# A change to a kernel

A Trainium2 kernel in raw Bass. Each change is traced through the code before it is run; then its result is given, and at the end why.

## The inputs

From the reference program:

~~~python
kernel_name = 'mk_xattn_ffn_d1_seqx_r8_5c8827'
~~~

The reference program's inputs, by name, type and shape:

~~~text
x: float32 [1, 1024, 128]
ctx_1024: float32 [1, 6404, 128]
L0_xattn_w_cq: float32 [128]
L0_xattn_b_cq: float32 []
L0_xattn_w_c: float32 [128]
L0_xattn_b_c: float32 []
L0_xattn_w_q: float32 [128]
L0_xattn_b_q: float32 []
L0_xattn_W_l: float32 [128, 512]
L0_xattn_b_l: float32 [128]
L0_ffn_wr: float32 [128, 8]
L0_ffn_br: float32 [8]
L0_ffn_w1: float32 [8, 128, 512]
L0_ffn_b1: float32 [8, 512]
L0_ffn_w2: float32 [8, 512, 128]
L0_ffn_b2: float32 [8, 128]
~~~

## The kernel

This version passes the check below. Parts that the changes do not touch are left out, as marked.

~~~python
import concourse.bass as bass
from concourse import mybir
from contextlib import ExitStack
import math
F32 = mybir.dt.float32
F16 = mybir.dt.float16
I32 = mybir.dt.int32
ACT = mybir.ActivationFunctionType
ALU = mybir.AluOpType
AX = mybir.AxisListType
P = 128
def build(nc, x, ctxT, ctx, w3, b3, wlT, b_l, wr, br, w1, b1, w2, b2, out):
    N, D = x.shape
    Q = ctx.shape[0]
    E, _, F = w1.shape
    T = N // P
# ... lines 17 to 20 left out
    FC = F // P
    CH = 512
    NCH = -(-Q // CH)
    GR = 2 * CH
    NG = -(-Q // GR)
    TW = GR // P
    TAILP = QP - (NG - 1) * GR
    QE = Q - (NG - 1) * GR
    GS = 16.0
# ... lines 30 to 41 stand in the diff
    SLOTS = 8
    PARTS = 4
    BANKS = 3
    CHUNK = 256
    def cols(k, size):
        return k * size, min((k + 1) * size, Q)
# ... lines 48 to 50 left out
    with es:
        def sb(name, shape, dt=F32):
            return es.enter_context(nc.sbuf_tensor(name, shape, dt))
        def sem(name):
            return es.enter_context(nc.semaphore(name))
        c_sb = sb("c_sb", [P, T, D])
# ... lines 57 to 59 left out
        stageT = sb("stageT", [P, Q])
        w1p = sb("w1p", [P, 2, E * F], F16)
        w2p = sb("w2p", [P, 2, E * F], F16)
# ... lines 63 to 65 left out
        S = sb("S", [P, SLOTS, GR])
# ... lines 67 to 69 left out
        PT = sb("PT", [P, 2 * QT, P], F16)
        a_sb = sb("a_sb", [P, N])
        g32 = a_sb
        idf = sb("idf", [P, P])
        ones = sb("ones", [P, P])
# ... lines 75 to 97 left out
        eb = sb("eb", [P, T])
        es1 = sb("es1", [P, 1])
# ... lines 100 to 103 left out
        wrs = sb("wrs", [P, E])
        brs = sb("brs", [P, E])
        stageN = PT[:, :, :].rearrange("p j c -> p (j c)").bitcast(F32)
        x_re = stageT[:, XRE:XRE + N].rearrange("p (t d) -> p t d", d=D)
        b12 = stageT[:, XRE + N:XRE + N + (F + D) // 2].bitcast(F16)
        pick = stageT[:, E * F:E * F + E * P // 2].bitcast(F16).rearrange("p (e w) -> p e w", w=P)
        empty = stageT[:, E * F + E * P // 2:E * F + E * P // 2 + ROW]
        before = sb("before", [P, P], F16)
        ones16 = sb("ones16", [P, P], F16)
# ... lines 113 to 119 stand in the diff
        aT, caT = qTh[:, 0:2 * N].bitcast(F32), qTh[:, 2 * N:4 * N].bitcast(F32)
        pay = qTl[:, 0:2 * T * ROW].bitcast(F32).rearrange("p (t w) -> p t w", w=ROW)
        at = [0]
        late = S[:, 3:SLOTS, :].rearrange("p s w -> p (s w)")
        def carve(n, dt=F32):
            at[0] += n
# ... lines 126 to 150 stand in the diff
        psS = [es.enter_context(nc.psum_tensor(f"psS{i}", [P, GR], F32)) for i in range(BANKS)]
        psX = es.enter_context(nc.psum_tensor("psX", [P, CH], F32))
        psO = es.enter_context(nc.psum_tensor("psO", [P, CH], F32))
        psA = [psO, psX]
# ... lines 155 to 199 left out
        eb_ready = sem("eb_ready")
        q2c_in_psum = sem("q2c_in_psum")
# ... lines 202 to 205 left out
        x2n_ready = sem("x2n_ready")
        x2T_in_psum = sem("x2T_in_psum")
        x2T_ready = sem("x2T_ready")
        router_in_psum = sem("router_in_psum")
        chosen_ready = sem("chosen_ready")
        ranks_in_psum = sem("ranks_in_psum")
        dve_chain = sem("dve_chain")
        route_consts = sem("route_consts")
# ... lines 214 to 218 left out
        slots_emptied = sem("slots_emptied")
        tokens_ready = sem("tokens_ready")
        experts_ready = sem("experts_ready")
        pos_ready = sem("pos_ready")
        rows_sent = sem("rows_sent")
        rows_landed = [sem(f"rows_landed{g}") for g in range(len(BATCHES))]
        xT_in_psum = sem("xT_in_psum")
        xT_high = sem("xT_high")
        xT_low = sem("xT_low")
        h_in_psum = sem("h_in_psum")
        h_high = sem("h_high")
        h_full = sem("h_full")
        h_low = sem("h_low")
        y_in_psum = sem("y_in_psum")
# ... lines 233 to 243 stand in the diff
        aT_psum = [psS[2][:, 0:CH], psS[2][:, CH:GR], psS[2][:, CH:GR], psO[:, 0:P]]
# ... lines 245 to 259 stand in the diff
            if pool_low(t, e):
                eng.wait_ge(low_pool_done, lows(t, e, True))
            else:
                eng.wait_ge(low_done, lows(t, e, False))
        def slot(t, e):
            return S[:, (t * (NG - 1) + e) % SLOTS, :] if e < NG - 1 else Send[:, t % 2, :]
        def bank(u, n):
            return psS[(u * NG + n) % BANKS]
# ... lines 268 to 273 left out
        def _(sp):
            sp.dma_start(x_sb[:, :, :], x.rearrange("(t p) d -> p t d", p=P)).then_inc(x_landed, 16)
            for n in range(NG):
                a, b = cols(n, GR)
                sp.dma_start(stageT[:, a:b], ctxT[:, a:b]).then_inc(qT_landed[n], 16)
# ... lines 279 to 286 left out
            sp.dma_start(wrs[:, :], wr).then_inc(late_landed, 16)
            sp.dma_start(wl[:, :, :], wlT.rearrange("(k p) o -> p k o", p=P)).then_inc(late_landed, 16)
# ... lines 289 to 292 left out
            sp.wait_ge(qTl_ready, len(DVE_LOW))
            sp.wait_ge(qTl_pool_ready, len(POOL_LOW))
            for k in range(H):
                sp.dma_start(stageT[:, k * WC:(k + 1) * WC].rearrange("p (e k d) -> p e k d", k=FC, d=D),
                             w2[k * n:(k + 1) * n].rearrange("e (k p) d -> p e k d", p=P)).then_inc(w_landed[H + k], 16)
            sp.dma_start(x_re, x.rearrange("(t p) d -> p t d", p=P)).then_inc(x_re_landed, 16)
            for r in (0, 32):
                sp.dma_start(b12f[r:r + E, 0:F], b1).then_inc(b12_landed, 16)
                sp.dma_start(b12f[r:r + E, F:F + D], b2).then_inc(b12_landed, 16)
            def transpose(t, e):
                wait_low(sp, t, e)
                if t > 0:
                    sp.wait_ge(pv_done, (t - 1) * NG + e + 1)
                else:
                    sp.wait_ge(qn_ready, e + 1)
                src, _, _, dst = piece(t, e)
                sp.dma_start_transpose(dst, src).then_inc(pT_landed[e], 16)
# ... lines 310 to 323 stand in the diff
            nc.gpsimd.memset(ones[:, :], 1.0).then_inc(consts_ready, 1)
            pool.wait_ge(consts_ready, 2)
            nc.gpsimd.affine_select(out=idf[:, :], in_=idf[:, :], compare_op=ALU.not_equal, fill=1.0, base=0,
                                    pattern=[[-1, P]], channel_multiplier=1).then_inc(consts_ready, 1)
            nc.gpsimd.memset(stageN[:, QF * D:QT * D], 0.0).then_inc(tail_zeroed, 1)
            nc.gpsimd.memset(Ptail[:, :, :], 0.0).then_inc(consts_ready, 1)
            for n in POOL_LOW:
                pool.wait_ge(qTh_ready, n + 1)
                for a in range(n * GR, (n + 1) * GR, CHUNK):
                    r = slice(a, a + CHUNK)
                    last = nc.gpsimd.tensor_tensor(qTl[:, r], stageT[:, r], qTh[:, r], ALU.subtract)
                last.then_inc(qTl_pool_ready, 1)
            for n in range(NG):
                pool.wait_ge(qnh_ready, n + 1)
                src, j0, j1 = ctx_rows(n)
                for j in range(j0, j1, 2):
                    k = min(j + 2, j1)
                    last = nc.gpsimd.tensor_tensor(qn[:, j:k, 1, :], src[:, j - j0:k - j0, :], qn[:, j:k, 0, :],
                                                   ALU.subtract)
                last.then_inc(qn_ready, 1)
            pool.wait_ge(late_gh_ready, 1)
            nc.gpsimd.tensor_tensor(gl[:, CH:N], g32[:, CH:N], gh[:, CH:N], ALU.subtract).then_inc(late_gl_ready, 1)
            step = [0]
            def then(ins):
                step[0] += 1
                ins.then_inc(route_consts, 1)
                pool.wait_ge(route_consts, step[0])
            def numbers(dst, n, pattern, base=0):
# ... lines 352 to 358 stand in the diff
                                         pattern=[[1, E], [-1, E]], channel_multiplier=0))
            then(nc.gpsimd.memset(ones16[:, :], 1.0))
            then(nc.gpsimd.affine_select(out=before[:, :], in_=ones16[:, :], compare_op=ALU.is_gt, fill=0.0, base=0,
                                         pattern=[[1, P]], channel_multiplier=-1))
            then(nc.gpsimd.iota(token[:, :], pattern=[[P, T]], base=0, channel_multiplier=1))
            def low_piece(t, e):
                pool.wait_ge(high_done, t * NG + e + 1)
                _, hi, lo, _ = piece(t, e)
                for a in range(0, GR, CHUNK):
                    r = slice(a, a + CHUNK)
                    last = nc.gpsimd.tensor_tensor(lo[:, r], slot(t, e)[:, r], hi[:, r], ALU.subtract)
                last.then_inc(low_pool_done, 1)
# ... lines 371 to 374 left out
            nc.gpsimd.tensor_tensor(b12[32:32 + E, :], b12f[32:32 + E, :], b12t[32:32 + E, :],
                                    ALU.subtract).then_inc(b12_ready, 1)
            pool.wait_ge(b12_ready, 1)
            nc.gpsimd.memset(empty[:, :], 0.0).then_inc(empty_ready, 1)
# ... lines 379 to 385 left out
            def split(n):
                parts, raw, at = (w1p, w1raw, n * WC) if n < H else (w2p, stageT, (n - H) * WC)
                src = raw[:, at:at + WC]
                pool.wait_ge(w_landed[n], 16)
                if n == H:
                    pool.wait_ge(w_low, H)
                for a in range(0, WC, CHUNK):
                    last = nc.gpsimd.tensor_copy(parts[:, 0, at + a:at + a + CHUNK], src[:, a:a + CHUNK])
                last.then_inc(w_high, 1)
                pool.wait_ge(w_high, n + 1)
                for a in range(0, WC, CHUNK):
                    last = nc.gpsimd.tensor_tensor(parts[:, 1, at + a:at + a + CHUNK], src[:, a:a + CHUNK],
                                                   parts[:, 0, at + a:at + a + CHUNK], ALU.subtract)
                last.then_inc(w_low, 1)
            low_piece(1, 3)
            pool.wait_ge(x_re_landed, 16)
            pool.wait_ge(late_landed, 16 * NLATE)
# ... lines 403 to 423 stand in the diff
                                        oob_is_err=False).then_inc(y_landed, 16)
            pool.wait_ge(y_landed, 16 * NB)
        @block.scalar
        def _(act):
            act.dma_start(vecs[:, 0:3], w3).then_inc(small_landed, 16)
            act.dma_start(b3s[:, :], b3.rearrange("(p o) -> p o", o=1)).then_inc(small_landed, 16)
            def deviation(n, t0, t1):
                act.wait_ge(var_ready, n)
                nc.scalar.activation(sc1[:, t0:t1], sc2[:, t0:t1], ACT.Sqrt).then_inc(sqrt_ready, 1)
# ... lines 433 to 435 left out
            for n in range(NG):
# ... lines 437 to 440 left out
                nc.scalar.copy(qTh[:, a:b], stageT[:, a:b]).then_inc(qTh_ready, 1)
# ... lines 442 to 455 left out
            nc.scalar.copy(gh[:, CH:N], g32[:, CH:N]).then_inc(late_gh_ready, 1)
# ... lines 457 to 461 left out
            def high(t, e):
# ... lines 463 to 470 left out
                _, hi, _, _ = piece(t, e)
                nc.scalar.copy(hi, slot(t, e)).then_inc(high_done, 1)
            for t in range(T):
# ... lines 474 to 488 stand in the diff
                nc.scalar.copy(xTp[:, 0, s0:s1, :], psXT[g % 2][:, 0:(s1 - s0) * P].rearrange("p (b w) -> p b w", w=P))\
                    .then_inc(xT_high, 1)
            def hidden(b):
                i = b % RING
                act.wait_ge(h_in_psum, b + 1)
                if b >= RING:
                    act.wait_ge(y_in_psum, b - RING + 1)
# ... lines 496 to 505 stand in the diff
        def _(dve):
            chain = [0]
            def link(ins):
                chain[0] += 1
                ins.then_inc(dve_chain, 1)
                dve.wait_ge(dve_chain, chain[0])
            norms = [0]
            def statistics(src, t0, t1):
                for t in range(t0, t1):
                    last = nc.vector.bn_stats(out=st[:, t, :], in_=src[:, t, :])
                link(last)
                for t in range(t0, t1):
                    last = nc.vector.bn_aggr(out=mv[:, t, :], in_=st[:, t, :])
                link(last)
            def normalise(src, dst, t0, t1, done):
                r = slice(t0, t1)
                nc.vector.tensor_scalar(sc2[:, r], mv[:, r, 1], EPS, None, ALU.add).then_inc(var_ready, 1)
                norms[0] += 1
                dve.wait_ge(sqrt_ready, norms[0])
                link(nc.vector.reciprocal(rstd[:, r], sc1[:, r]))
                link(nc.vector.tensor_tensor(sc1[:, r], rstd[:, r], rstd[:, r], ALU.mult))
                link(nc.vector.tensor_tensor(sc1[:, r], sc1[:, r], sc2[:, r], ALU.mult))
                link(nc.vector.tensor_scalar(sc1[:, r], sc1[:, r], -0.5, 1.5, ALU.mult, ALU.add))
                link(nc.vector.tensor_tensor(rstd[:, r], rstd[:, r], sc1[:, r], ALU.mult))
                for t in range(t0, t1):
                    nc.vector.tensor_scalar(dst[:, t, :], src[:, t, :], mv[:, t, 0:1], rstd[:, t:t + 1],
                                            ALU.subtract, ALU.mult).then_inc(done, 1)
# ... lines 533 to 570 left out
            def low(t, e):
                if pool_low(t, e):
                    return
                dve.wait_ge(high_done, t * NG + e + 1)
                _, hi, lo, _ = piece(t, e)
                nc.vector.tensor_tensor(lo, slot(t, e), hi, ALU.subtract).then_inc(low_done, 1)
            def attended(t):
                acc = psA[t % 2]
                nc.vector.tensor_reduce(out=Ls[:, :], in_=Lp[:, t * NG:(t + 1) * NG], axis=AX.X,
                                        op=ALU.add).then_inc(o_small, 1)
                dve.wait_ge(o_small, 3 * t + 1)
                nc.vector.reciprocal(Li[:, :], Ls[:, :]).then_inc(o_small, 1)
                dve.wait_ge(o_small, 3 * t + 2)
                dve.wait_ge(pv_done, (t + 1) * NG)
                nc.vector.tensor_scalar(otmp[:, :], acc[:, 0:D], Li[:, :], None, ALU.mult).then_inc(o_small, 1)
                dve.wait_ge(o_small, 3 * t + 3)
                nc.vector.scalar_tensor_tensor(out=a_sb[:, t * D:(t + 1) * D], in0=acc[:, D:2 * D],
                                               scalar=Li[:, :], in1=otmp[:, :], op0=ALU.mult,
                                               op1=ALU.add).then_inc(o_out, 1)
# ... lines 590 to 596 left out
            for u in range(1, T):
# ... lines 598 to 606 left out
                if u == 1:
                    dve.wait_ge(row_term_in_psum, 1)
                    nc.vector.tensor_copy(row_term[:, :], psX[:, 0:T]).then_inc(row_term_ready, 1)
            low(T - 2, NG - 1)
            def transposed(g):
                t0, t1 = TURNS[g]
# ... lines 613 to 615 left out
                link(nc.vector.tensor_copy(aT[:, a:b], aT_psum[g][:, 0:b - a]))
                nc.vector.tensor_tensor(caT[:, a:b], aT[:, a:b], cT[:, a:b], ALU.mult).then_inc(caT_ready, 1)
            def residual(g):
                dve.wait_ge(x_re_ready, 1)
                t0, t1 = GROUPS[g]
                dve.wait_ge(z_in_psum, g + 1)
                dve.wait_ge(scores_in_psum, T * NG)
# ... lines 623 to 698 stand in the diff
                s0, s1 = BATCHES[g]
                dve.wait_ge(xT_high, g + 1)
                nc.vector.tensor_tensor(xTp[:, 1, s0:s1, :],
                                        psXT[g % 2][:, 0:(s1 - s0) * P].rearrange("p (b w) -> p b w", w=P),
                                        xTp[:, 0, s0:s1, :], ALU.subtract).then_inc(xT_low, 1)
            def hidden_low(b):
                i = b % RING
                dve.wait_ge(h_full, b + 1)
# ... lines 707 to 731 stand in the diff
            def turn_c(h):
                for t in range(h * H, (h + 1) * H):
                    pe.wait_ge(c_ready, t + 1)
                    last = nc.tensor.transpose(cT_psum[h][:, (t - h * H) * P:(t - h * H + 1) * P], c_sb[:, t, :],
                                               idf[:, :])
                last.then_inc(cT_in_psum, 1)
            turn_c(0)
            def scores(u, c):
                a, b = cols(c, CH)
# ... lines 741 to 743 left out
                dst = bank(u, n)[:, (c % 2) * CH:(c % 2) * CH + b - a]
# ... lines 745 to 747 left out
                last = nc.tensor.matmul(dst, g_l, qTh[:, a:b], start=False, stop=True)
                if c % 2 == 1 or c == NCH - 1:
                    last.then_inc(scores_in_psum, 1)
# ... lines 751 to 794 left out
            def turn_a(g):
                t0, t1 = TURNS[g]
                pe.wait_ge(o_out, t1)
                if g == 2:
                    pe.wait_ge(caT_ready, 2)
                for t in range(t0, t1):
                    last = nc.tensor.transpose(aT_psum[g][:, (t - t0) * P:(t - t0 + 1) * P],
                                               a_sb[:, t * D:(t + 1) * D], idf[:, :])
                last.then_inc(aT_in_psum, 1)
            def linear_a(g):
                t0, t1 = TURNS[g]
# ... lines 806 to 809 left out
                for t in range(t0, t1):
                    k = t // H if t < T - 1 else 2
                    dst = z_psum[k][:, (t - GROUPS[k][0]) * D:(t - GROUPS[k][0] + 1) * D]
                    r = slice(t * P, (t + 1) * P)
                    nc.tensor.matmul(dst, aT[:, r], wl[:, 1, :], start=(t == GROUPS[k][0]), stop=False,
                                     skip_group_check=True)
                    nc.tensor.matmul(dst, caT[:, r], wl[:, 2, :], start=False, stop=False, skip_group_check=True)
            def linear_c(g):
                t0, t1 = GROUPS[g]
                pe.wait_ge(wc2_ready, 1)
                for t in range(t0, t1):
# ... lines 821 to 944 stand in the diff
    import concourse.bacc as _bacc
    from concourse import mybir as _mybir
    from concourse.bass_utils import run_bass_kernel_spmd as _run
    a = {k: _np.asarray(v) for k, v in inputs.items()}
    arrays = {
# ... lines 950 to 952 left out
        "in_w3": _np.stack([a["L0_xattn_w_cq"], a["L0_xattn_w_q"], a["L0_xattn_w_c"]], axis=1),
# ... lines 954 to 971 left out
~~~

## The check

Each version is built for the chip and then run in the instruction-level simulator with its race detector on. The run must end, and the outputs must be finite and agree with the reference within bounds. A version can fail by a data race, a semaphore race, a deadlock, NaN or inf, wrong values, a read of memory that it has not written, or a refusal by the build. The simulator fills memory that was never written with NaN and refuses most reads of bytes that still belong to an earlier tile.

## Change 1, to the kernel above

~~~diff
--- before.py
+++ after.py
@@ -30,12 +30,15 @@
     LIFT = 14 * math.log(2.0)
     EPS = 1e-5
     WC = E * F // (T // 2)
-    NB = T + E - 1
+    TA = T - 1
+    NB = TA + E - 1
+    NBLK = E + NB
     ROUTE_CONSTS = 17
     NSMALL, NLATE = 2, 4
     ROW = 2 * D + 1
     NOWHERE = 1 << 20
     RING = 3
+    FILLS = -(-NB // RING)
     BATCHES = ((0, 3), (3, 7), (7, 11), (11, NB))
     XRE = E * F + (F + D) + (F + D) // 2
     AHEAD = 5
@@ -113,7 +116,7 @@
         iota_e = sb("iota_e", [P, E])
         ints = sb("ints", [P, NB * E], I32)
         w1raw = w2p[:, :, :].rearrange("p a n -> p (a n)").bitcast(F32)
-        kedge = sb("kedge", [P, E, T])
+        kedge = sb("kedge", [P, E, TA])
         slot_no = sb("slot_no", [P, NB, E])
         tri = sb("tri", [P, E, E])
         token = sb("token", [P, T], I32)
@@ -126,25 +129,28 @@
             got = late[:, at[0] - n:at[0]]
             return got.bitcast(dt) if dt != F32 else got
         rows = carve(NB * ROW).rearrange("p (b w) -> p b w", w=ROW)
-        more = carve(E * T).rearrange("p (a b) -> p a b", b=T)
-        rank = carve(T * E).rearrange("p (a b) -> p a b", b=E)
+        more = carve(E * TA).rearrange("p (a b) -> p a b", b=TA)
+        below = carve(E * E).rearrange("p (a b) -> p a b", b=E)
+        rank = carve(TA * E).rearrange("p (a b) -> p a b", b=E)
         rsc = carve(T * E).rearrange("p (a b) -> p a b", b=E)
         cand = carve(T * E).rearrange("p (a b) -> p a b", b=E)
+        mask = carve(E)
         past = carve(NB * E).rearrange("p (a b) -> p a b", b=E)
-        oneh = carve(T * E // 2, F16).rearrange("p (a b) -> p a b", b=E)
+        oneh = carve(TA * E // 2, F16).rearrange("p (a b) -> p a b", b=E)
         nblk, sblk, eblk = carve(E), carve(E), carve(E)
-        posf, rmx, bexpf = carve(T), carve(T), carve(NB)
-        pos, bexp = carve(T, I32), carve(NB, I32)
+        posf, rmx, bexpf = carve(TA), carve(T), carve(NB)
+        pos, bexp = carve(TA, I32), carve(NB, I32)
         parts_ring = Phl[:, :, :, :].rearrange("p r a w -> p (r a w)")
         hp = parts_ring[:, 0:RING * 2 * F].rearrange("p (r a f) -> p r a f", r=RING, a=2)
         x2n = pay[:, :, 0:D]
         x1 = pay[:, :, D:2 * D]
         x2T = S[:, 0, :]
         hf = parts_ring[:, RING * 2 * F:RING * 4 * F].bitcast(F32).rearrange("p (r f) -> p r f", f=F)
-        xTp = S[:, 1:3, :].rearrange("p r w -> p (r w)")[:, 0:NB * P].bitcast(F16)\
+        xTp = S[:, 1:3, :].rearrange("p r w -> p (r w)")[:, 0:(NB + 1) * P].bitcast(F16)\
             .rearrange("p (a b w) -> p a b w", a=2, w=P)
         yf = stageT[:, 0:NB * D].rearrange("p (b d) -> p b d", d=D)
         yt = stageT[:, NB * D:(NB + RING) * D].rearrange("p (r d) -> p r d", d=D)
+        y7 = stageT[:, (NB + RING) * D:(NB + RING + E) * D].rearrange("p (e d) -> p e d", d=D)
         x_sb = S[:, SLOTS - 1, :].rearrange("p (t d) -> p t d", d=D)
         b12f = stageT[0:40, E * F:E * F + F + D]
         b12t = stageT[0:40, E * F + F + D:E * F + F + D + (F + D) // 2].bitcast(F16)
@@ -233,11 +239,19 @@
         y_part = sem("y_part")
         y_ready = sem("y_ready")
         y_landed = sem("y_landed")
+        x7T_in_psum = sem("x7T_in_psum")
+        x7T_ready = sem("x7T_ready")
+        x7T_high = sem("x7T_high")
+        x7T_low = sem("x7T_low")
+        router7_in_psum = sem("router7_in_psum")
+        mask_ready = sem("mask_ready")
+        out7_landed = sem("out7_landed")
         xs = nc.dram_tensor("rows_by_expert", [NB * P, ROW], F32).ap()
         block = es.enter_context(nc.Block())
         psH = [psS[i][:, 0:CH] for i in range(RING)]
         psY = [psS[i][:, CH:CH + 2 * D] for i in range(RING)]
         psXT = [psX, psO]
+        X_TURN = [E - 1, E + 1] + [E + s0 - 3 for s0, _ in BATCHES[2:]]
         H = T // 2
         GROUPS = ((0, H), (H, T - 1), (T - 1, T))
         TURNS = ((0, H), (H, T - 2), (T - 2, T - 1), (T - 1, T))
@@ -245,15 +259,16 @@
         z_psum = [psS[0][:, 0:CH], psS[1][:, 0:CH], psO[:, P:P + D]]
         x2T_psum = [psS[2][:, 0:CH], psS[2][:, CH:GR]]
         cT_psum = [psO, psX]
-        router_psum = psS[0][:, CH:CH + T * E]
-        rank_psum, count_psum = psS[0][:, 0:T * E], psS[1][:, 0:E]
+        router_psum = psS[0][:, CH:CH + TA * E]
+        rank_psum, count_psum = psS[0][:, 0:TA * E], psS[1][:, 0:E]
+        x7T_psum, router7_psum = psO[:, 2 * P:3 * P], psX[:, 0:E]
         POOL_LOW = (0, 2, 5)
         DVE_LOW = [n for n in range(NG) if n not in POOL_LOW]
         def ctx_rows(n):
             j0, j1 = n * 8, min(n * 8 + 8, QT)
             return stageN[:, j0 * D:j1 * D].rearrange("p (j d) -> p j d", d=D), j0, j1
         def pool_low(t, e):
-            return e == 3 and 0 < t < T - 1
+            return e == 3 and 0 < t < T - 1 or e in (1, 4) and t == T - 1
         def lows(t, e, mine):
             return sum(pool_low(u, n) == mine for u in range(t + 1) for n in range(NG) if (u, n) <= (t, e))
         def wait_low(eng, t, e):
@@ -310,14 +325,19 @@
             for t in range(T):
                 for e in range(NG):
                     transpose(t, e)
-                    if e == 5 and 1 <= t <= NB // RING:
+                    if e == 5 and 1 <= t <= FILLS:
                         sp.wait_ge(empty_ready, 2)
-                        sp.dma_start(xs[(t - 1) * RING * P:t * RING * P, :].rearrange("(k p) w -> p k w", p=P),
-                                     empty[:, :].unsqueeze(1).broadcast_to([P, RING, ROW])).then_inc(slots_emptied, 16)
-            sp.wait_ge(rows_sent, 16 * T)
+                        k0, k1 = (t - 1) * RING, min(t * RING, NB)
+                        sp.dma_start(xs[k0 * P:k1 * P, :].rearrange("(k p) w -> p k w", p=P),
+                                     empty[:, :].unsqueeze(1).broadcast_to([P, k1 - k0, ROW]))\
+                            .then_inc(slots_emptied, 16)
+            sp.wait_ge(rows_sent, 16 * TA)
             for g, (s0, s1) in enumerate(BATCHES):
                 sp.dma_start(rows[:, s0:s1, :],
                              xs[s0 * P:s1 * P, :].rearrange("(b p) w -> p b w", p=P)).then_inc(rows_landed[g], 16)
+            sp.wait_ge(y_ready, E)
+            sp.dma_start(out[TA * P:N, :], y7[:, E - 1, :]).then_inc(out7_landed, 16)
+            sp.wait_ge(out7_landed, 16)
         @block.gpsimd
         def _(pool):
             nc.gpsimd.memset(idf[:, :], 0.0).then_inc(consts_ready, 1)
@@ -352,7 +372,7 @@
                 then(nc.gpsimd.iota(ints[:, 0:n], pattern=pattern, base=base, channel_multiplier=0))
                 then(nc.gpsimd.tensor_copy(dst, ints[:, 0:n]))
             numbers(iota_e[:, :], E, [[1, E]])
-            numbers(kedge[:, :, :].rearrange("p e k -> p (e k)"), E * T, [[0, E], [P, T]])
+            numbers(kedge[:, :, :].rearrange("p e k -> p (e k)"), E * TA, [[0, E], [P, TA]])
             numbers(slot_no[:, :, :].rearrange("p b e -> p (b e)"), NB * E, [[P, NB], [0, E]])
             then(nc.gpsimd.memset(tri[:, :, :], float(P)))
             then(nc.gpsimd.affine_select(out=tri[:, :, :], in_=tri[:, :, :], compare_op=ALU.is_gt, fill=0.0, base=0,
@@ -403,21 +423,24 @@
             nc.gpsimd.tensor_tensor(x_re, x_re, blr[:, :].unsqueeze(1).broadcast_to([P, T, D]),
                                     ALU.add).then_inc(x_re_ready, 1)
             split(0)
+            splits = {2: (1,), 3: (2, 3), 4: (4,), 5: (5, 6), 6: (7,)}
             for t in range(2, T - 1):
                 low_piece(t, 3)
-                split(t - 1)
-            split(T - 2)
-            split(T - 1)
-            pool.wait_ge(x2n_ready, T)
-            nc.gpsimd.tensor_copy(pay[:, :, 2 * D:ROW].bitcast(I32), token[:, :].unsqueeze(2)).then_inc(tokens_ready, 1)
+                for n in splits[t]:
+                    split(n)
+            low_piece(T - 1, 1)
+            low_piece(T - 1, 4)
+            pool.wait_ge(x2n_ready, TA)
+            nc.gpsimd.tensor_copy(pay[:, 0:TA, 2 * D:ROW].bitcast(I32),
+                                  token[:, 0:TA].unsqueeze(2)).then_inc(tokens_ready, 1)
             pool.wait_ge(tokens_ready, 1)
-            pool.wait_ge(slots_emptied, 16 * (NB // RING))
+            pool.wait_ge(slots_emptied, 16 * FILLS)
             pool.wait_ge(pos_ready, 1)
-            for t in range(T):
+            for t in range(TA):
                 pool.indirect_dma_start(out=xs, out_offset=bass.IndirectOffsetOnAxis(ap=pos[:, t:t + 1], axis=0),
                                         in_=pay[:, t, :], in_offset=None).then_inc(rows_sent, 16)
             for b in range(NB):
-                pool.wait_ge(y_ready, b + 1)
+                pool.wait_ge(y_ready, E + b + 1)
                 pool.indirect_dma_start(out=out, out_offset=bass.IndirectOffsetOnAxis(
                                             ap=rows[:, b, 2 * D:ROW].bitcast(I32), axis=0),
                                         in_=yf[:, b, :], in_offset=None, bounds_check=N - 1,
@@ -474,15 +497,21 @@
                 for e in range(NG):
                     exp_piece(t, e)
                     high(t, e)
-                    if t == T - 1 and e == 2:
+                    if t == T - 1 and e == 1:
                         act.wait_ge(nM_ready, 1)
                         nc.scalar.activation(eb[:, :], Mrow[:, :], ACT.Exp, bias=nM[:, :],
                                              accum_out=es1[:, :]).then_inc(eb_ready, 1)
             act.wait_ge(eb_ready, 1)
             nc.scalar.activation(warm[:, 1:2], es1[:, :], ACT.Sqrt)
-            deviation(3, 0, H)
-            deviation(4, H, T)
+            deviation(3, 0, TA)
+            for g, (a, b) in enumerate(((0, H), (H, TA))):
+                act.wait_ge(x2T_in_psum, g + 1)
+                nc.scalar.copy(x2T[:, a * P:b * P], x2T_psum[g][:, 0:(b - a) * P]).then_inc(x2T_ready, 1)
+            deviation(4, TA, T)
             nc.scalar.activation(warm[:, 2:3], es1[:, :], ACT.Gelu)
+            act.wait_ge(x7T_in_psum, 1)
+            nc.scalar.copy(xTp[:, 0, NB, :], x7T_psum).then_inc(x7T_high, 1)
+            nc.scalar.copy(x2T[:, TA * P:N], x7T_psum).then_inc(x7T_ready, 1)
             def x_high(g):
                 s0, s1 = BATCHES[g]
                 act.wait_ge(xT_in_psum, g + 1)
@@ -496,10 +525,9 @@
                     act.wait_ge(h_low, b - RING + 1)
                 nc.scalar.activation(hp[:, i, 0, :], psH[i], ACT.Gelu).then_inc(h_high, 1)
                 nc.scalar.activation(hf[:, i, :], psH[i], ACT.Gelu).then_inc(h_full, 1)
-            x_high(0)
-            for b in range(NB):
+            for b in range(NBLK):
                 for g, (s0, _) in enumerate(BATCHES):
-                    if g and b == max(s0 - 3, 0):
+                    if b == X_TURN[g]:
                         x_high(g)
                 hidden(b)
         @block.vector
@@ -623,76 +651,75 @@
                 link(nc.vector.tensor_tensor(x1[:, t0:t1, :],
                                              z_psum[g][:, 0:(t1 - t0) * D].rearrange("p (t d) -> p t d", d=D),
                                              x_re[:, t0:t1, :], ALU.add))
-            def router_operand(h):
-                dve.wait_ge(x2T_in_psum, h + 1)
-                nc.vector.tensor_copy(x2T[:, h * H * P:(h + 1) * H * P], x2T_psum[h][:, :]).then_inc(x2T_ready, 1)
-            attended(T - 3)
             dve.wait_ge(max_parts, T)
             dve.wait_ge(row_term_ready, 1)
             link(nc.vector.tensor_tensor(Mrow[:, :], mx[:, :], row_term[:, :], ALU.add))
             nc.vector.tensor_reduce(out=m1[:, :], in_=Mrow[:, :], axis=AX.X, op=ALU.max).then_inc(m1_ready, 1)
+            attended(T - 3)
             low(T - 1, 0)
             dve.wait_ge(m1T_in_psum, 1)
             nc.vector.tensor_reduce(out=m2[:, :], in_=psS[1][0:1, 0:P], axis=AX.X, op=ALU.max).then_inc(m2_ready, 1)
             transposed(0)
-            low(T - 1, 1)
             dve.wait_ge(top_in_psum, 1)
             nc.vector.tensor_scalar(nM[:, :], psS[0][:, CH:CH + 1], -1.0, None, ALU.mult).then_inc(nM_ready, 1)
+            low(T - 1, 2)
             transposed(1)
-            low(T - 1, 2)
+            attended(T - 2)
             low(T - 1, 3)
-            attended(T - 2)
-            low(T - 1, 4)
             dve.wait_ge(q2c_in_psum, 1)
             link(nc.vector.reciprocal(Bi[:, :], psS[1][:, CH:CH + 1]))
             link(nc.vector.tensor_tensor(q2c[:, :], psS[0][:, CH:CH + 1], Bi[:, :], ALU.mult))
             dve.wait_ge(late_landed, 16 * NLATE)
             nc.vector.scalar_tensor_tensor(out=wc2[:, :], in0=wl[:, 3, :], scalar=q2c[:, :], in1=wl[:, 0, :],
                                            op0=ALU.mult, op1=ALU.add).then_inc(wc2_ready, 1)
-            low(T - 1, 5)
             transposed(2)
-            low(T - 1, 6)
             residual(0)
             statistics(x1, 0, H)
-            normalise(x1, x2n, 0, H, x2n_ready)
+            low(T - 1, 5)
+            low(T - 1, 6)
             residual(1)
-            statistics(x1, H, T - 1)
+            statistics(x1, H, TA)
+            normalise(x1, x2n, 0, TA, x2n_ready)
             attended(T - 1)
             transposed(3)
-            router_operand(0)
+            iob = iota_e[:, :].unsqueeze(1)
+            def best(logits, t0, t1):
+                n, r = t1 - t0, slice(t0, t1)
+                io = iob.broadcast_to([P, n, E])
+                link(nc.vector.tensor_tensor(rsc[:, r, :], logits.rearrange("p (t e) -> p t e", e=E),
+                                             brs[:, :].unsqueeze(1).broadcast_to([P, n, E]), ALU.add))
+                link(nc.vector.tensor_reduce(out=rmx[:, r], in_=rsc[:, r, :], axis=AX.X, op=ALU.max))
+                link(nc.vector.tensor_tensor(cand[:, r, :], rsc[:, r, :],
+                                             rmx[:, r].unsqueeze(2).broadcast_to([P, n, E]), ALU.is_lt))
+                link(nc.vector.scalar_tensor_tensor(out=cand[:, r, :], in0=cand[:, r, :], scalar=float(E), in1=io,
+                                                    op0=ALU.mult, op1=ALU.add))
+                link(nc.vector.tensor_reduce(out=rmx[:, r], in_=cand[:, r, :], axis=AX.X, op=ALU.min))
+                return io, rmx[:, r].unsqueeze(2).broadcast_to([P, n, E])
+            dve.wait_ge(route_consts, ROUTE_CONSTS)
+            dve.wait_ge(router_in_psum, 1)
+            io, first = best(router_psum, 0, TA)
+            nc.vector.tensor_tensor(oneh[:, :, :], io, first, ALU.is_equal).then_inc(chosen_ready, 1)
             residual(2)
-            statistics(x1, T - 1, T)
-            normalise(x1, x2n, H, T, x2n_ready)
-            router_operand(1)
-            dve.wait_ge(router_in_psum, 1)
-            link(nc.vector.tensor_tensor(rsc[:, :, :], router_psum.rearrange("p (t e) -> p t e", e=E),
-                                         brs[:, :].unsqueeze(1).broadcast_to([P, T, E]), ALU.add))
-            link(nc.vector.tensor_reduce(out=rmx[:, :], in_=rsc[:, :, :], axis=AX.X, op=ALU.max))
-            link(nc.vector.tensor_tensor(cand[:, :, :], rsc[:, :, :],
-                                         rmx[:, :].unsqueeze(2).broadcast_to([P, T, E]), ALU.is_lt))
-            dve.wait_ge(route_consts, ROUTE_CONSTS)
-            iob = iota_e[:, :].unsqueeze(1).broadcast_to([P, T, E])
-            link(nc.vector.scalar_tensor_tensor(out=cand[:, :, :], in0=cand[:, :, :], scalar=float(E), in1=iob,
-                                                op0=ALU.mult, op1=ALU.add))
-            link(nc.vector.tensor_reduce(out=rmx[:, :], in_=cand[:, :, :], axis=AX.X, op=ALU.min))
-            nc.vector.tensor_tensor(oneh[:, :, :], iob, rmx[:, :].unsqueeze(2).broadcast_to([P, T, E]),
-                                    ALU.is_equal).then_inc(chosen_ready, 1)
+            statistics(x1, TA, T)
             dve.wait_ge(ranks_in_psum, 1)
-            link(nc.vector.tensor_tensor(more[:, :, :], count_psum.unsqueeze(2).broadcast_to([P, E, T]),
+            link(nc.vector.tensor_tensor(more[:, :, :], count_psum.unsqueeze(2).broadcast_to([P, E, TA]),
                                          kedge[:, :, :], ALU.is_gt))
             link(nc.vector.tensor_reduce(out=nblk[:, :], in_=more[:, :, :], axis=AX.X, op=ALU.add))
-            link(nc.vector.tensor_tensor(more[:, :, :], tri[:, :, :],
+            link(nc.vector.tensor_tensor(below[:, :, :], tri[:, :, :],
                                          nblk[:, :].unsqueeze(1).broadcast_to([P, E, E]), ALU.mult))
-            link(nc.vector.tensor_reduce(out=sblk[:, :], in_=more[:, :, :], axis=AX.X, op=ALU.add))
+            link(nc.vector.tensor_reduce(out=sblk[:, :], in_=below[:, :, :], axis=AX.X, op=ALU.add))
             link(nc.vector.tensor_tensor(rank[:, :, :], rank_psum.rearrange("p (t e) -> p t e", e=E),
-                                         sblk[:, :].unsqueeze(1).broadcast_to([P, T, E]), ALU.add))
+                                         sblk[:, :].unsqueeze(1).broadcast_to([P, TA, E]), ALU.add))
             link(nc.vector.tensor_tensor(rank[:, :, :], rank[:, :, :], oneh[:, :, :], ALU.mult))
             link(nc.vector.tensor_reduce(out=posf[:, :], in_=rank[:, :, :], axis=AX.X, op=ALU.add))
             nc.vector.tensor_copy(pos[:, :], posf[:, :]).then_inc(pos_ready, 1)
+            normalise(x1, x2n, TA, T, x2n_ready)
             link(nc.vector.scalar_tensor_tensor(out=eblk[:, :], in0=nblk[:, :], scalar=float(P), in1=sblk[:, :],
                                                 op0=ALU.mult, op1=ALU.add))
             link(nc.vector.tensor_tensor(past[:, :, :], eblk[:, :].unsqueeze(1).broadcast_to([P, NB, E]),
                                          slot_no[:, :, :], ALU.is_le))
+            dve.wait_ge(x7T_high, 1)
+            nc.vector.tensor_tensor(xTp[:, 1, NB, :], x7T_psum, xTp[:, 0, NB, :], ALU.subtract).then_inc(x7T_low, 1)
             link(nc.vector.tensor_reduce(out=bexpf[:, :], in_=past[:, :, :], axis=AX.X, op=ALU.add))
             nc.vector.tensor_scalar(bexp[:, :], bexpf[:, :], float(E - 1), None, ALU.min).then_inc(experts_ready, 1)
             def x_low(g):
@@ -707,25 +734,39 @@
                 nc.vector.tensor_tensor(hp[:, i, 1, :], hf[:, i, :], hp[:, i, 0, :], ALU.subtract).then_inc(h_low, 1)
             def finish_half(b):
                 dve.wait_ge(y_in_psum, b + 1)
-                nc.vector.tensor_tensor(yt[:, b % RING, :], psY[b % RING][:, D:2 * D], rows[:, b, D:2 * D],
-                                        ALU.add).then_inc(y_part, 1)
+                half, t = psY[b % RING][:, D:2 * D], yt[:, b % RING, :]
+                if b >= E:
+                    nc.vector.tensor_tensor(t, half, rows[:, b - E, D:2 * D], ALU.add).then_inc(y_part, 1)
+                    return
+                dve.wait_ge(mask_ready, 1)
+                dve.wait_ge(y_ready, b)
+                nc.vector.scalar_tensor_tensor(out=t, in0=half, scalar=mask[:, b:b + 1],
+                                               in1=x1[:, TA, :] if b == 0 else y7[:, b - 1, :],
+                                               op0=ALU.mult, op1=ALU.add).then_inc(y_part, 1)
             def finish(b):
                 dve.wait_ge(y_in_psum, b + 1)
                 dve.wait_ge(y_part, b + 1)
-                nc.vector.tensor_tensor(yf[:, b, :], psY[b % RING][:, 0:D], yt[:, b % RING, :],
-                                        ALU.add).then_inc(y_ready, 1)
-            x_low(0)
-            for b in range(NB):
+                half, t = psY[b % RING][:, 0:D], yt[:, b % RING, :]
+                if b >= E:
+                    nc.vector.tensor_tensor(yf[:, b - E, :], half, t, ALU.add).then_inc(y_ready, 1)
+                    return
+                nc.vector.scalar_tensor_tensor(out=y7[:, b, :], in0=half, scalar=mask[:, b:b + 1], in1=t,
+                                               op0=ALU.mult, op1=ALU.add).then_inc(y_ready, 1)
+            for b in range(NBLK):
                 for g, (s0, _) in enumerate(BATCHES):
-                    if g and b == max(s0 - 3, 0):
+                    if b == X_TURN[g]:
                         x_low(g)
                 if b >= 1:
                     finish_half(b - 1)
                 hidden_low(b)
                 if b >= 1:
                     finish(b - 1)
-            finish_half(NB - 1)
-            finish(NB - 1)
+                if b == 0:
+                    dve.wait_ge(router7_in_psum, 1)
+                    io, first = best(router7_psum, TA, T)
+                    nc.vector.tensor_tensor(mask[:, :].unsqueeze(1), io, first, ALU.is_equal).then_inc(mask_ready, 1)
+            finish_half(NBLK - 1)
+            finish(NBLK - 1)
         @block.tensor
         def _(pe):
             pe.wait_ge(consts_ready, 3)
@@ -821,124 +862,143 @@
                     last = nc.tensor.matmul(z_psum[g][:, (t - t0) * D:(t - t0 + 1) * D], cT[:, t * P:(t + 1) * P],
                                             wc2[:, :], start=False, stop=(t == t1 - 1), skip_group_check=True)
                 last.then_inc(z_in_psum, 1)
-            def turn_x2(h):
-                pe.wait_ge(x2n_ready, (h + 1) * H)
-                for t in range(h * H, (h + 1) * H):
-                    last = nc.tensor.transpose(x2T_psum[h][:, (t - h * H) * P:(t - h * H + 1) * P], x2n[:, t, :],
-                                               idf[:, :])
-                last.then_inc(x2T_in_psum, 1)
-            def router(h):
-                pe.wait_ge(x2T_ready, h + 1)
-                for t in range(h * H, (h + 1) * H):
-                    last = nc.tensor.matmul(router_psum[:, t * E:(t + 1) * E], x2T[:, t * P:(t + 1) * P], wrs[:, :],
-                                            start=True, stop=True)
-                if h == 1:
-                    last.then_inc(router_in_psum, 1)
+            def turn_x2():
+                pe.wait_ge(x2n_ready, TA)
+                for g, (t0, t1) in enumerate(((0, H), (H, TA))):
+                    for t in range(t0, t1):
+                        last = nc.tensor.transpose(x2T_psum[g][:, (t - t0) * P:(t - t0 + 1) * P], x2n[:, t, :],
+                                                   idf[:, :])
+                    last.then_inc(x2T_in_psum, 1)
+            def router():
+                for g, (t0, t1) in enumerate(((0, H), (H, TA))):
+                    pe.wait_ge(x2T_ready, g + 1)
+                    for t in range(t0, t1):
+                        last = nc.tensor.matmul(router_psum[:, t * E:(t + 1) * E], x2T[:, t * P:(t + 1) * P],
+                                                wrs[:, :], start=True, stop=True)
+                last.then_inc(router_in_psum, 1)
+            def mean_context():
+                pe.wait_ge(eb_ready, 1)
+                for t in range(T):
+                    nc.tensor.matmul(psS[0][:, CH:CH + 1], c_sb[:, t, :], eb[:, t:t + 1],
+                                     start=(t == 0), stop=(t == T - 1))
+                nc.tensor.matmul(psS[1][:, CH:CH + 1], ones[:, :], es1[:, :], start=True, stop=True)\
+                    .then_inc(q2c_in_psum, 1)
+            weighted(T - 2, 2)
             pe.wait_ge(scores_out, T * NG)
             turn_a(0)
-            turn_a(1)
             pe.wait_ge(m1_ready, 1)
             nc.tensor.transpose(psS[1][0:1, 0:P], m1[:, :], idf[:, :]).then_inc(m1T_in_psum, 1)
-            weighted(T - 2, 2)
             weighted(T - 2, 3)
+            turn_a(1)
             pe.wait_ge(m2_ready, 1)
             nc.tensor.matmul(psS[0][:, CH:CH + 1], ones[0:1, :], m2[:, :], start=True, stop=True)\
                 .then_inc(top_in_psum, 1)
             weighted(T - 2, 4)
+            weighted(T - 2, 5)
             linear_a(0)
-            weighted(T - 2, 5)
+            weighted(T - 2, 6)
+            mean_context()
             linear_a(1)
-            weighted(T - 2, 6)
-            pe.wait_ge(eb_ready, 1)
-            for t in range(T):
-                nc.tensor.matmul(psS[0][:, CH:CH + 1], c_sb[:, t, :], eb[:, t:t + 1], start=(t == 0), stop=(t == T - 1))
-            nc.tensor.matmul(psS[1][:, CH:CH + 1], ones[:, :], es1[:, :], start=True, stop=True)\
-                .then_inc(q2c_in_psum, 1)
             weighted(T - 1, 0)
-            weighted(T - 1, 1)
             turn_a(2)
             linear_c(0)
-            weighted(T - 1, 2)
-            weighted(T - 1, 3)
+            weighted(T - 1, 1)
             linear_a(2)
             linear_c(1)
-            for e in (4, 5, 6):
+            for e in range(2, NG):
                 weighted(T - 1, e)
-            turn_x2(0)
+            turn_x2()
             turn_a(3)
+            router()
             linear_a(3)
             linear_c(2)
-            router(0)
-            turn_x2(1)
-            router(1)
             pe.wait_ge(chosen_ready, 1)
             nc.tensor.matmul(rank_psum, before[:, :], oneh[:, :, :].rearrange("p t e -> p (t e)"),
                              start=True, stop=False, skip_group_check=True)
-            for t in range(T - 1):
-                nc.tensor.matmul(rank_psum[:, (t + 1) * E:T * E], ones16[:, :],
-                                 oneh[:, t, :].unsqueeze(1).broadcast_to([P, T - 1 - t, E]),
-                                 start=False, stop=(t == T - 2), skip_group_check=True)
-            for t in range(T):
-                last = nc.tensor.matmul(count_psum, ones16[:, :], oneh[:, t, :], start=(t == 0), stop=(t == T - 1))
+            for t in range(TA - 1):
+                nc.tensor.matmul(rank_psum[:, (t + 1) * E:TA * E], ones16[:, :],
+                                 oneh[:, t, :].unsqueeze(1).broadcast_to([P, TA - 1 - t, E]),
+                                 start=False, stop=(t == TA - 2), skip_group_check=True)
+            for t in range(TA):
+                last = nc.tensor.matmul(count_psum, ones16[:, :], oneh[:, t, :], start=(t == 0), stop=(t == TA - 1))
             last.then_inc(ranks_in_psum, 1)
+            pe.wait_ge(x2n_ready, T)
+            nc.tensor.transpose(x7T_psum, x2n[:, TA, :], idf[:, :]).then_inc(x7T_in_psum, 1)
+            def router_last():
+                pe.wait_ge(x7T_ready, 1)
+                nc.tensor.matmul(router7_psum, x2T[:, TA * P:N], wrs[:, :], start=True, stop=True)\
+                    .then_inc(router7_in_psum, 1)
             def turn(g):
                 s0, s1 = BATCHES[g]
                 pe.wait_ge(rows_landed[g], 16)
+                if g == 0:
+                    pe.wait_ge(mask_ready, 1)
                 if g >= 2:
                     pe.wait_ge(xT_low, g - 1)
                 for b in range(s0, s1):
                     last = nc.tensor.transpose(psXT[g % 2][:, (b - s0) * P:(b - s0 + 1) * P], rows[:, b, 0:D], idf[:, :])
                 last.then_inc(xT_in_psum, 1)
             expert_reg = [pe.alloc_register(f"expert{j}") for j in range(NB)]
+            def where(first, size):
+                return slice(first, first + size) if isinstance(first, int) else bass.ds(first, size)
             def up(b):
-                i, e = b % RING, ex[b]
-                g = [s0 <= b < s1 for s0, s1 in BATCHES].index(True)
-                pe.wait_ge(xT_low, g + 1)
+                i, j = b % RING, b - E if b >= E else NB
+                if b >= E:
+                    e = ex[b - E]
+                    g = [s0 <= j < s1 for s0, s1 in BATCHES].index(True)
+                    pe.wait_ge(xT_low, g + 1)
+                else:
+                    e = b
+                    pe.wait_ge(x7T_low, 1)
                 if b >= RING:
                     pe.wait_ge(h_full, b - RING + 1)
                 for f in range(FC):
                     dst = psH[i][:, f * P:(f + 1) * P]
-                    w_h, w_l = (w1p[:, a, bass.ds(e * F + f * P, P)] for a in range(2))
-                    nc.tensor.matmul(dst, w_h, xTp[:, 0, b, :], start=True, stop=False)
-                    nc.tensor.matmul(dst, w_h, xTp[:, 1, b, :], start=False, stop=False)
-                    nc.tensor.matmul(dst, w_l, xTp[:, 0, b, :], start=False, stop=False)
+                    w_h, w_l = (w1p[:, a, where(e * F + f * P, P)] for a in range(2))
+                    nc.tensor.matmul(dst, w_h, xTp[:, 0, j, :], start=True, stop=False)
+                    nc.tensor.matmul(dst, w_h, xTp[:, 1, j, :], start=False, stop=False)
+                    nc.tensor.matmul(dst, w_l, xTp[:, 0, j, :], start=False, stop=False)
                     last = nc.tensor.matmul(dst, b12[:, f * P:(f + 1) * P],
-                                            pick[:, bass.ds(e, 1), :].rearrange("p o w -> p (o w)"),
+                                            pick[:, where(e, 1), :].rearrange("p o w -> p (o w)"),
                                             start=False, stop=True)
                 last.then_inc(h_in_psum, 1)
             def down(b):
-                i, e = b % RING, ex[b]
+                i, e = b % RING, ex[b - E] if b >= E else b
                 if b >= RING:
                     pe.wait_ge(y_ready, b - RING + 1)
                 pe.wait_ge(h_high, b + 1)
                 for f in range(FC):
                     nc.tensor.matmul(psY[i].rearrange("p (a d) -> p a d", a=2), hp[:, i, 0, f * P:(f + 1) * P],
-                                     w2p[:, :, bass.ds(e * F + f * P, P)],
+                                     w2p[:, :, where(e * F + f * P, P)],
                                      start=(f == 0), stop=False, skip_group_check=True)
-                nc.tensor.matmul(psY[i][:, 0:D], pick[:, bass.ds(e, 1), :].rearrange("p o w -> p (o w)"),
+                nc.tensor.matmul(psY[i][:, 0:D], pick[:, where(e, 1), :].rearrange("p o w -> p (o w)"),
                                  b12[:, F:F + D], start=False, stop=False, skip_group_check=True)
                 pe.wait_ge(h_low, b + 1)
                 for f in range(FC):
                     last = nc.tensor.matmul(psY[i][:, 0:D], hp[:, i, 1, f * P:(f + 1) * P],
-                                            w2p[:, 0, bass.ds(e * F + f * P, P)],
+                                            w2p[:, 0, where(e * F + f * P, P)],
                                             start=False, stop=(f == FC - 1), skip_group_check=True)
                 last.then_inc(y_in_psum, 1)
             pe.wait_ge(b12_ready, 1)
             pe.wait_ge(route_consts, ROUTE_CONSTS)
             pe.wait_ge(w_low, T)
-            pe.wait_ge(experts_ready, 1)
-            pe.reg_load(expert_reg, bexp[0:1, :])
-            ex = [pe.snap(r, min_val=0, max_val=E - 1) for r in expert_reg]
-            turn(0)
             up(0)
-            turn(1)
+            router_last()
             up(1)
-            for b in range(NB):
+            for b in range(NBLK):
+                if b == E - 4:
+                    pe.wait_ge(experts_ready, 1)
+                    pe.reg_load(expert_reg, bexp[0:1, :])
+                    ex = [pe.snap(r, min_val=0, max_val=E - 1) for r in expert_reg]
+                if b == E - 2:
+                    turn(0)
                 for g, (s0, _) in enumerate(BATCHES):
-                    if g >= 2 and b == s0 - 5:
+                    if g >= 2 and b == E + s0 - 5:
                         turn(g)
-                if b + 2 < NB:
+                if b + 2 < NBLK:
                     up(b + 2)
+                if b == E - 2:
+                    turn(1)
                 down(b)
 def kernel(**inputs):
     import numpy as _np
~~~

### Trace

1. Hunks in diff order.
- Constants: TA = 7, NB = 14, NBLK = 22, FILLS = 5 (T = 8, E = 8 from the `tri`/`more` shapes; D = P = 128, F = 512, NG = 7).
- `kedge` narrows to TA. The `late` carve is re-cut with `below` and `mask`. `xTp` keeps 15 blocks, now NB + 1, and `y7` is new in stageT.
- Seven semaphores, `X_TURN`, narrower router/rank views, `x7T_psum` in psO, `router7_psum` in psX. `pool_low` gains (7,1) and (7,4).
- SP: the fill loop, `rows_sent` count, a direct store of the last 128 tokens.
- Pool: iota sizes, a new split schedule, two more low pieces, TA sends, `y_ready` offset by E.
- ACT: `eb` one piece earlier, x2T copies moved here, x7T copies, 22 hidden blocks.
- DVE: reordered tail, `best`, masked `finish`.
- PE: reordered tail, `router_last`, dense blocks 0..7 before the routed blocks.

2. Carve. `late` has 5*1024 = 5120 words. rows 3598, more to 3654, below 3718, rank 3774, rsc 3838, cand 3902, mask 3910, past 4022, oneh 4050, three E vectors 4074, posf 4081, rmx 4089, bexpf 4103, pos 4110, bexp 4124. It fits. `xTp` takes 15*128 = 1920 of 2048 words, exactly 2*15*128 fp16. `y7` spans stageT 2176..3200, below `pick` at 4096. Those bytes held raw w2, last read by Pool's splits. PE waits `w_low` 8 before `up(0)`, and DVE writes y7 only after `y_in_psum`, so that reuse is ordered.

3. Low pieces. Does the count still match? Pool runs (1,3)..(6,3), then (7,1), (7,4): values 1..8, as `lows` counts them. DVE keeps (7,0), (7,2), (7,3), (7,5), (7,6) in order. Pool reads slots 43%8 = 3 and 46%8 = 6, and slot 6 later holds rsc and cand. The DVE write to rsc follows `router_in_psum`, and attended(7) before it waits `pv_done` 56. The path from Pool's low to that count runs through `wait_low` on SP, `pT_landed` and weighted; weighted's own wait lines are left out, but `pT_landed[e]` is its only printed producer.

4. Splits. 0, then 1, 2-3, 4, 5-6, 7: all eight, in order, and `split(4)` waits `w_low` 4, which has been produced.

5. Tail deadlock, ACT stopped at (7,1) for `nM_ready`. DVE: Mrow, m1, attended(5), low(7,0) (needs high_done 50, already issued), m1T. PE: weighted(6,2), turn_a(0), m1T, weighted(6,3), turn_a(1) (o_out 6 from attended(5)), m2, top. None of these needs ACT past (7,1) on the printed lines. The wait on `scores_out` 56 also preceded nM before the change; its producer is left out.

6. Onward. low(7,2) comes after nM, and ACT proceeds. attended(6) needs weighted(6,6), which precedes `mean_context`. wc2 follows q2c. turn_a(2) asks caT_ready 2, and transposed(1) precedes attended(6). linear_c(0) needs wc2. DVE's transposed(2) needs turn_a(2), which PE issues before linear_c(0). low(7,5) and low(7,6) come before residual(1), whose z count 2 PE produces without them. PE's weighted(7,2..6) then lead to turn_x2. No cycle.

7. Normalise and deviation. The third normalise covers 0..TA and ACT's `deviation(3, 0, TA)` matches; the fourth matches `deviation(4, TA, T)`. Between them ACT copies x2T after `x2T_in_psum` 1 and 2, from turn_x2, which needs only x2n_ready 7. DVE reaches the fourth after `ranks_in_psum`; PE supplies that before it waits x2n_ready 8. This closes.

8. PSUM. turn_x2 writes both psS[2] banks after x2n_ready 7, hence after transposed(2). Router writes psS[0] upper after the q2c read, and rank and count overwrite the z banks after residual(0) and (1). x7T goes to psO after x2n_ready 8, so after residual(2) read psO. `up(0)` overwrites rank_psum and `up(1)` count_psum; both wait x7T_low, issued after DVE's reads of them. turn(0) writes psX after `mask_ready`, behind the router7 read. turn(1) writes psO after router_last waited `x7T_ready` and up(0) waited `x7T_low`.

9. One overlap in psO: ACT's second x7T copy can run beside DVE's read of `x7T_psum`, released by `x7T_high`. The Trainium skill's PSUM page counts two engines reading one bank × quadrant at once as a collision. This pair is open as a hardware hazard. Whether the checker reports a read against a read cannot be settled from the printed lines; no byte is written, so the values are not in doubt there.

10. Routing. 896 tokens over 8 experts need at most 7 + 7 = 14 blocks, equal to NB. Fills: (0,3), (3,6), (6,9), (9,12), (12,14), five of them, and Pool waits 80. Sends are 7, and SP waits 112. `more` is [P,8,7] against kedge [P,8,7]; `below` is [P,8,8] against tri. Pool tags pay[:, 0:7] after x2n_ready 7, and x1 of those tiles is linked before x2n.

11. Main loop. PE: up(0), router_last, up(1); b = 0: up(2), down(0). DVE at b = 0: hidden_low(0), then router7 and mask. finish_half(0) at b = 1 has mask. At b = 4 the experts load; `ex` is first used in up(8). At b = 6: turn(0), up(8) waiting xT_low 1. ACT and DVE serve it at b = 7, needing hidden(6) and down(5), both earlier. turn(1) then down(6). At b = 9 up(11) needs xT_low 2, served at ACT/DVE b = 9 after down(7). turn(2) at 10, served at 12, used by up(15) at 13; turn(3) at 14, served at 16, used by up(19) at 17. Last: up(21) is j = 13, down(21).

12. Masked sum. y7[b] = half0*mask + (half1*mask + y7[b-1]), started from x1[:, 7]. `dve.wait_ge(y_ready, b)` orders the reuse. Each instruction has one PSUM input and an fp32 [P,1] scalar, so it is legal. `where` takes Python ints for b < 8 and `bass.ds` otherwise.

13. Output. SP waits y_ready 8, which finish(7) raises, then stores rows 896..1023. Pool's scatters run from y_ready 9, with nothing ordering the two. Do bytes overlap? Pool's tokens are below 896 and empty rows fall to `bounds_check`, so the actual rows are disjoint. Only a checker that takes a scatter to cover all of `out` would object.

14. No wait cycle or wrong count appears. The riskiest new access is the SP store beside Pool's scatters into `out`, closed by `token[:, 0:TA]` keeping rows disjoint. Next is the double read of psO, which changes no value. A pass is expected, with a data race as the remaining risk.

Verdict before the run: it passes the check (chance of passing: 73 in 100).

### Result

The version failed with a data race.

~~~text
PsumBankConflict: PSUM bank conflict (core 0): DVE READ(psO) and the earlier Activation READ(psO) both use PSUM bank 7, partitions 0-31, and nothing orders them: the earlier instruction is Activation instruction #144 and engine DVE is only synchronized with Activation instructions through #143.
Prior Instruction I-875 : ACT TensorCopy out=[dt.float32@S_set+896:[[8192, 128], [1, 128]]] in=[dt.float32@psO_set+256:[[512, 128], [1, 128]]]  update:S[x7T_ready]++1
Current Instruction I-1559 : DVE TensorTensor wait:S[x7T_high]>=1 out=[dt.float16@S_set+5760:[[16384, 128], [1, 128]]] in=[dt.float32@psO_set+256:[[512, 128], [1, 128]], dt.float16@S_set+3840:[[16384, 128], [1, 128]]] op=AluOpType.subtract  update:S[x7T_low]++1
~~~

## Trying a fix

Step 9 found this overlap. I-1559 waits only `x7T_high` (Activation #143), while I-875 (#144, raising `x7T_ready`) still reads psO, bank 7. DVE must wait for `x7T_ready` as well; `x7T_high` stays for `xTp[:, 0, NB, :]`. No second such pair was found in the printed lines.

~~~diff
--- before.py
+++ after.py
@@ -720,4 +720,5 @@
                                          slot_no[:, :, :], ALU.is_le))
             dve.wait_ge(x7T_high, 1)
+            dve.wait_ge(x7T_ready, 1)
             nc.vector.tensor_tensor(xTp[:, 1, NB, :], x7T_psum, xTp[:, 0, NB, :], ALU.subtract).then_inc(x7T_low, 1)
             link(nc.vector.tensor_reduce(out=bexpf[:, :], in_=past[:, :, :], axis=AX.X, op=ALU.add))
~~~

Both ACT reads of `x7T_psum` now complete before the DVE read. ACT issues the two copies back to back with no wait between them, so the added wait closes no cycle, and the count 1 is the only one ever raised. The fault may have hidden a later one: the SP store into `out` beside Pool's scatters is still unordered, and a checker that takes a scatter to cover all of `out` would report it. Chance of passing: 77 in 100.

The patched version passed the check.

The patched version passed, so the run confirms that waiting for both copies orders the ACT reads before the DVE read; the patched version was not run on a chip. The patch cures the fault. It gives up the overlap of the DVE subtract with ACT's second copy, which was the hazard itself. The order could also be set on ACT's side, before the second copy. The store and the scatters into `out`, named as a risk, passed unchanged.

## Why change 1 failed

The deciding rule, that two engines may not use one bank and quadrant unordered even when both only read, is on the Trainium skill's PSUM page and in the message.

Before the change, `router_operand` on DVE made the `x2T` copies, and ACT read each `psXT` batch once, so the wait for `xT_high` covered ACT's whole use of the tile.

A chip would be harmed if the two reads overlap: the skill page measured ScalarE-read against VectorE-read on one bank and quadrant as raising `PSUM_COLLISION` on 20 of 20 executes, with colliding reads mostly returning wrong data. This kernel's overlap on a chip was not run.

The trace in hindsight. Step 9 found the pair and then let it go. It cited the rule that reads collide, yet left open "Whether the checker reports a read against a read" and added that "the values are not in doubt there". That last claim is false: the skill page says colliding readers mostly get wrong data, so both `xTp` and `x2T` were in doubt.

The check's own list counts a data race as a failure, and the cited rule makes the unordered pair a hazard, so the expected pass did not follow from the step's own finding.

Step 14 ranked the SP store beside Pool's scatters as the riskiest access. The patched version has the same store and scatters, and the check accepted them. Step 14 also repeats that the double read of psO "changes no value", which is false for the same reason as in step 9. The order of psO reuse in step 8 is sound, but it covers PE's writes against other accesses, not these two readers.

To carry over. When a change adds an access by one engine to a PSUM bank and quadrant that another engine also uses, check that something orders the two, even when both only read and whichever columns they touch. A wait for an earlier instruction of the other engine does not by itself order a later one.
